# A change to a kernel

A Trainium2 kernel in raw Bass. Each change is traced through the code before it is run; then its result is given, and at the end why.

## The inputs

The reference program's inputs, by name, type and shape:

~~~text
x: float32 [6250, 128]
src: int32 [200000]
dst: int32 [200000]
edge_attr_16: float32 [200000, 16]
edge_weight: float32 [200000]
L0_gnn_w_q: float32 [128, 128]
L0_gnn_w_k: float32 [128, 128]
L0_gnn_w_v: float32 [128, 128]
L0_gnn_w_o: float32 [128, 128]
L0_gnn_b_o: float32 [128]
L1_gnn_W_rel: float32 [128, 128]
L1_gnn_b_rel: float32 [128]
L1_gnn_W_root: float32 [128, 128]
L2_gnn_W_self: float32 [2, 128, 128]
L2_gnn_b_self: float32 [2, 128]
L2_gnn_W_neigh: float32 [2, 128, 128]
L2_gnn_b_neigh: float32 [2, 128]
L2_gnn_layer_bias: float32 [2, 128]
L2_gnn_W_agg: float32 [128, 128]
L2_gnn_b_agg: float32 [128]
L3_gnn_W: float32 [4, 128, 32]
L3_gnn_a_l: float32 [4, 32, 1]
L3_gnn_a_r: float32 [4, 32, 1]
L3_gnn_bias: float32 [128]
~~~

## The kernel

This version passes the check below. Parts that the changes do not touch are left out, as marked.

~~~python
from contextlib import ExitStack
import concourse.bass as bass
from concourse import mybir
P = 128
N = 6250
E = 200000
D = 128
EDGE_ATTRS = 16
TILES = -(-E // P)
BLOCKS = -(-N // P)
GROUP = 7
GROUPS = BLOCKS // GROUP
TCOLS = -(-TILES // P)
AGG_W = 132
HEADS0, DH0 = 8, 16
HEADS3, DH3 = 4, 32
SCALE0 = DH0 ** -0.5
EPS = 1e-5
SLOPE = 0.2
ROW3 = HEADS3 * (DH3 + 2)
BIG = 1e38
PAIRS = BLOCKS * P // 2
BPAIRS = P // 2
HI2 = 2 * BLOCKS
SEG = HI2 + 2
NSEG = 3
ROUND = 16
BATCH = 8
CHUNK = P
BSTEPS = -(-(TILES + PAIRS) // ROUND) * ROUND
BROUNDS = BSTEPS // ROUND
BCHUNKS = -(-BSTEPS // CHUNK)
BCOLS = BCHUNKS * CHUNK
PER_LOOP = 2
LOOPS = (BCHUNKS - 1) // PER_LOOP
assert LOOPS * PER_LOOP == BCHUNKS - 1
BANK = 512
BANKS = 4
SLOTS = PAIRS + 2 * ROUND
FIELDS = 5
F_LO, F_Q, F_W, F_SIG, F_DST = range(FIELDS)
COUNTED, WEIGHTED, SIGMOID = range(NSEG)
KINDS = 4
R_CUR, R_NEXT, R_PREV, R_PLACE = range(KINDS)
WIN = 64
WSLOTS = WIN * P
WEDGES = WSLOTS - 1
WINDOWS = -(-E // WEDGES)
LAST_TILES = -(-(E - (WINDOWS - 1) * WEDGES + 1) // P)
TILES3 = (WINDOWS - 1) * WIN + LAST_TILES
STEPS3 = TILES3 + BLOCKS - 1
DEPTH = 3
ROWS3 = DEPTH * WIN
HALVES = P // WIN
TCOLS3 = -(-STEPS3 // P)
ROUNDS3 = (WINDOWS - 1) // DEPTH
PADN = E + 13000
RIGHT_N = P * 1664
STEP_KINDS = 5
S_ROW, S_CUR, S_NEXT, S_PREV, S_BLOCK = range(STEP_KINDS)
TAB_KINDS = 3
T_SRC, T_CARRY, T_PLACE = range(TAB_KINDS)
SUB = 8
HOTS = 2
assert ROUNDS3 * DEPTH == WINDOWS - 1 and HALVES * WIN == P and TCOLS3 * P >= WINDOWS * WIN
assert (TCOLS3 * HALVES - 1) * WEDGES + WSLOTS + 2 <= min(PADN, RIGHT_N + 2)
PAD_DST = 20000.0
assert GROUPS * GROUP == BLOCKS and TILES <= TCOLS * P
AGG2, HEADS = range(2)
PASSES = 2
L0, L1, L2A, L2B = range(4)
LAYER_SEG = (SIGMOID, COUNTED, WEIGHTED, WEIGHTED)
LAGS = (2, 1, 1, 1)
CRING = 3
ALU = mybir.AluOpType
ACT = mybir.ActivationFunctionType
AX = mybir.AxisListType.X
# ... lines 78 to 80 left out
DVE_ONLY = (mybir.EngineType.DVE,)
SP_ONLY = (mybir.EngineType.SP,)
PE_ONLY = (mybir.EngineType.PE,)
ACT_ONLY = (mybir.EngineType.Activation,)
def build(nc, x, src, dst, edge_attr, edge_weight, w, out):
    ctx = ExitStack()
    with ctx:
        def sb(name, shape, dt=F32):
            return ctx.enter_context(nc.sbuf_tensor(name, shape, dt))
        def sem(name):
            return ctx.enter_context(nc.semaphore(name))
        def dram(name, shape, dt=F32):
            return nc.dram_tensor(name, shape, dt, kind="Internal").ap()
# ... lines 94 to 107 left out
        X = sb("X", [P, BLOCKS, D])
        field = sb("field", [P, 2 * BLOCKS * D + 20608])
        H = field[:, 0:BLOCKS * D].rearrange("p (b f) -> p b f", f=D)
# ... lines 111 to 117 left out
        iota = sb("iota", [P, P])
        pidx = sb("pidx", [P, 1])
        ident = sb("ident", [P, P])
# ... lines 121 to 124 left out
        W_NAMES = ("q", "k", "v", "o", "rel", "root", "self0", "self1", "neigh0", "neigh1", "agg", "heads", "left", "right")
        B_NAMES = ("o", "rel", "self0", "neigh0", "layer0", "self1", "neigh1", "layer1", "agg", "out")
        params = sb("params", [P, len(W_NAMES) + len(B_NAMES), D])
        w_all = params[:, 0:len(W_NAMES), :]
        W = {k: w_all[:, i, :] for i, k in enumerate(W_NAMES)}
# ... lines 130 to 147 left out
        before = sb("before", [P, 3, BLOCKS])
# ... lines 149 to 170 left out
        def carve(base):
            at = [0]
            def piece(n):
                at[0] += n
                assert at[0] <= base.shape[-1], (at[0], base.shape)
                return base[:, at[0] - n:at[0]]
            return piece
        piece = carve(arena)
        attr_stage = piece(6 * P * EDGE_ATTRS)
        TR = piece(TCOLS * FIELDS * P).rearrange("p (c k e) -> p c k e", k=FIELDS, e=P)
        piece = carve(H2flat)
        edge_i = [piece(TCOLS * P).bitcast(I32) for _ in range(3)]
        flag_rows = piece(CHUNK)[0:BCHUNKS, :]
        tile_row, pair_row = (piece(2 * CHUNK)[0:BCHUNKS, :].rearrange("p (i s) -> p i s", i=2) for _ in range(2))
        pair_row_i = piece(KINDS * CHUNK)[0:BCHUNKS, :].bitcast(I32).rearrange("p (i s) -> p i s", i=KINDS)
        piece = carve(arena)
        evac = [piece(NSEG * ROUND * SEG).rearrange("p (w c) -> p w c", w=NSEG) for _ in range(2)]
        prod = [piece(BATCH * NSEG * SEG).rearrange("p (s c) -> p s c", s=BATCH) for _ in range(2)]
        place_hot = [piece(BATCH * P).rearrange("p (s c) -> p s c", s=BATCH) for _ in range(2)]
        step_stage = [piece(FIELDS * P).rearrange("p (k e) -> p k e", k=FIELDS) for _ in range(2)]
        step_tab = [piece(FIELDS * P).rearrange("p (k s) -> p k s", k=FIELDS) for _ in range(2)]
        piece = carve(arena)
        adj_in = [piece(BPAIRS * SEG).rearrange("p (g c) -> p g c", c=SEG) for _ in range(CRING)]
        piece = carve(work[:, :, :].rearrange("p i f -> p (i f)"))
        h_stage, yT, hT, vs, vsT, lin = ([piece(D) for _ in range(CRING)] for _ in range(6))
        kv = [piece(2 * D) for _ in range(CRING)]
        norm_b = [small[:, i, 0:12] for i in range(CRING)]
        head_score = [small[:, 3 + i, 0:HEADS0] for i in range(CRING)]
        piece = carve(arena)
        HT = piece(BLOCKS * ROW3).rearrange("p (b h f) -> p b h f", h=HEADS3, f=DH3 + 2)
        piece = carve(H2flat)
# ... lines 202 to 204 left out
        piece = carve(field[:, :])
        AGGX = piece((BLOCKS + 1) * AGG_W)
        AGG = AGGX[:, AGG_W:].rearrange("p (b f) -> p b f", f=AGG_W)
# ... lines 208 to 211 left out
        piece = carve(work[:, :, :].rearrange("p i f -> p (i f)"))
# ... lines 213 to 221 left out
        win_right = place_rows[0:WIN, 0:DEPTH * HEADS3, :].rearrange("p c e -> p (c e)").rearrange("p (i e h) -> p i e h", i=DEPTH, h=HEADS3)
        win_tab = cmp[:, 0:DEPTH * TAB_KINDS * WIN].rearrange("p (i k t) -> p i k t", i=DEPTH, k=TAB_KINDS)
        win_step = bank_rows[:, :, :, :].rearrange("p a k s -> p (a k s)")[:, 0:DEPTH * STEP_KINDS * WIN]\
            .rearrange("p (i k s) -> p i k s", i=DEPTH, k=STEP_KINDS)
        win_dst = small[:, :, :].rearrange("p i f -> p (i f)")[0:WIN, 0:DEPTH * (P + 2)].bitcast(I32)\
            .rearrange("p (i e) -> p i e", i=DEPTH)
        psum = ctx.enter_context(nc.psum_tensor("psum", [P, 8 * BANK], F32))
        ps = [psum[:, i * 2 * BANK:(i + 1) * 2 * BANK] for i in range(4)]
        banks = psum[:, 0:BANKS * BANK]
        ps_tab = [psum[:, 4 * BANK:5 * BANK], psum[:, 5 * BANK:5 * BANK + P]]
        ps_y = [psum[:, i * BANK:i * BANK + 2 * D] for i in range(CRING)]
        ps_t = psum[:, 3 * BANK:3 * BANK + D]
        ps_kv = psum[:, 4 * BANK:4 * BANK + 2 * D]
        ps_q = psum[:, 5 * BANK:5 * BANK + D]
        ps_o = psum[:, 6 * BANK:6 * BANK + D]
        ps_v = psum[:, 7 * BANK:7 * BANK + D]
        loaded_x = sem("loaded_x")
        loaded_edges = sem("loaded_edges")
        loaded_attr = [sem(f"loaded_attr{i}") for i in range(5)]
# ... lines 241 to 264 left out
        bank_rows_stored = sem("bank_rows_stored")
        bank_rows_loaded = sem("bank_rows_loaded")
        step_index_ready = sem("step_index_ready")
        bases_loaded = sem("bases_loaded")
        step_rows_landed = [sem(f"step_rows_landed{i}") for i in range(2)]
        chunk_open = sem("chunk_open")
        step_rows_shifted = sem("step_rows_shifted")
        step_rows_turned = sem("step_rows_turned")
        step_tab_ready = sem("step_tab_ready")
        banks_cleared = sem("banks_cleared")
        group_hot = sem("group_hot")
        batch_ready = sem("batch_ready")
        step_added = sem("step_added")
        pair_copied = sem("pair_copied")
        pairs_stored = [sem(f"pairs_stored{i}") for i in range(2)]
        adj_loaded = [sem(f"adj_loaded{i}") for i in range(CRING)]
        h_staged = sem("h_staged")
        h_turned = sem("h_turned")
        hT_copied = sem("hT_copied")
# ... lines 284 to 369 left out
        def tiled(a, width):
            yield slice(0, P), slice(0, fullc), a[0:fullc * P * P * width].rearrange("(c p e) -> p c e", p=P, e=P * width)
            yield slice(0, rest), fullc, a[fullc * P * P * width:full_tiles * P * width].rearrange("(p e) -> p e", e=P * width)
            yield slice(rest, rest + 1), fullc, a[full_tiles * P * width:].rearrange("(p e) -> p e", p=1)
        WLOADS = len(W) + len(bias)
        attr = edge_attr.rearrange("e a -> (e a)")
        EAW = P * EDGE_ATTRS
        LOGITS = TR[:, :, F_SIG, :]
        moments0 = cmp[:, 0:BLOCKS * 2].rearrange("p (b m) -> p b m", m=2)
        root0, scale0, shift0 = (cmp[:, BLOCKS * i:BLOCKS * (i + 1)] for i in (2, 3, 4))
        ATTR = [(slice(3 * i, 3 * i + 3), (i % 2) * 3 * EAW) for i in range(4)] + [(slice(12, 13), 0)]
        def grp_of(t, g):
            return t[:, bass.ds(g * GROUP, GROUP), :]
        def one(t, b):
            return t[:, b, :] if isinstance(b, int) else t[:, bass.ds(b, 1), :].rearrange("p a f -> p (a f)")
        def col(t, b):
            return t[:, b:b + 1] if isinstance(b, int) else t[:, bass.ds(b, 1)]
        def strided(a, first, *steps):
            return bass.AP(tensor=a.tensor, offset=first, ap=[list(s) for s in steps])
        def bank3(i):
            return psum[:, i * BANK:(i + 1) * BANK]
        ps_el, ps_alpha, ps_chain, ps_seam = (bank3(4 + i) for i in range(4))
        LAYER_H = ((H, H2), (H2, H), (H, H2), (H2, H))
        NB = BLOCKS
        def over_blocks(engine, layer, body):
            more = LAGS[layer]
            for b in range(CRING):
                body(b, b, 0)
            with engine.Fori(1, NB // CRING) as k:
                for j in range(CRING):
                    body(k * CRING + j, CRING + j, k)
            for b in range(NB - NB % CRING, NB + more):
                body(b, b, b // CRING)
        def ring(layer, j, back=0):
            return (layer * NB + j - back) % CRING
        TAB_LOADS = 7
        def span_of(a, w, n):
            view = strided(a, 0, [WEDGES, TCOLS3 * HALVES], [P, WIN], [1, n])
            return view[bass.ds(w, 1), :, :].rearrange("a p e -> (a p) e")
        def right_span(w):
            view = strided(right_edges, 0, [WEDGES * HEADS3, TCOLS3 * HALVES], [P * HEADS3, WIN], [1, P * HEADS3])
            return view[bass.ds(w, 1), :, :].rearrange("a p e -> (a p) e")
# ... lines 412 to 454 left out
            def load_banks(c, slot):
                sp.dma_start(bank_rows[:, slot, :, :],
                             bank_rows_d.rearrange("(a k) s -> a k s", a=1)[:, :, bass.ds(c * CHUNK, CHUNK)])\
                    .then_inc(bank_rows_loaded, 16)
# ... lines 459 to 492 left out
                def body(b, j, u):
                    if j >= NB:
                        return
                    n = b + layer * NB
                    slot = ring(layer, j)
                    sp.wait_ge(y_summed, n + 1)
                    at = b * (BPAIRS * SEG) + SEG
                    sp.dma_start(adj_in[slot].rearrange("p g c -> p (g c)"),
                                 rows_d[:, at:at + BPAIRS * SEG] if isinstance(b, int) else rows_d[:, bass.ds(at, BPAIRS * SEG)])\
                        .then_inc(adj_loaded[slot], 16)
# ... lines 503 to 511 left out
            def load_tab(w, i):
                sp.dma_start(win_tab[:, i, :, :].rearrange("p k t -> p (k t)"),
                             tab_d[bass.ds(w, 1), :, :, :].rearrange("a p k t -> (a p) (k t)")).then_inc(tab_loaded[i], 16)
                sp.dma_start(win_step[0:1, i, :, :],
                             step_d.rearrange("(a k) s -> a k s", a=1)[:, :, bass.ds(w * WIN, WIN)]).then_inc(step_loaded[i], 16)
            def load_edges(w, i):
                sp.dma_start(win_dst[:, i, :], span_of(dst_pad, w, P + 2)).then_inc(edges_loaded[i], 16)
                sp.dma_start(win_logw[:, i, :], span_of(logw_pad, w, P)).then_inc(edges_loaded[i], 16)
            def load_right(w, i):
                sp.dma_start(win_right[:, i, :, :].rearrange("p e h -> p (e h)"),
                             right_span(w)).then_inc(right_loaded[i], 16)
# ... lines 523 to 539 left out
            def reload(k, i, ahead, inputs):
                w = k * DEPTH + i
                sp.wait_ge(row_added, w * WIN + (WIN + ADDED3))
                sp.sem_inc(window_open, 1)
                sp.wait_ge(block_copied, w * WIN + (WIN + COPIED3))
                sp.sem_inc(window_open, 1)
                load_tab(w + ahead, i)
                if inputs:
                    load_edges(w + ahead, i)
                    load_right(w + ahead, i)
# ... lines 550 to 564 left out
        def _(pool):
# ... lines 566 to 629 left out
            def store_tab(kind, t):
                pool.dma_start(tab_w[:, :, :, kind, :].rearrange("e c h t -> e (c h) t"), t.rearrange("e (w t) -> e w t", t=WIN))\
                    .then_inc(tab_stored, 16)
# ... lines 633 to 659 left out
            for w_ in range(WINDOWS):
                pool.indirect_dma_start(out=right0[:, w_, :], out_offset=None, in_=right_table,
                                        in_offset=bass.IndirectOffsetOnAxis(ap=dst0[:, w_:w_ + 1], axis=0),
                                        bounds_check=BLOCKS * P - 1, oob_is_err=False).then_inc(right0_loaded, 16)
            pool.wait_ge(heads_stored, 16 * GROUPS)
            def gather_rows(k, i, n):
                pool.wait_ge(tab_loaded[i], k * 16 + 16)
                for t in range(n):
                    if t % SUB == 0:
                        pool.wait_ge(row_added, k * ROWS3 + (i * WIN + min(t + SUB, n)))
                        pool.sem_inc(window_open, 1)
                    pool.indirect_dma_start(out=rows3[:, (i * WIN + t) * ROW3:(i * WIN + t + 1) * ROW3], out_offset=None, in_=head_table,
                                            in_offset=bass.IndirectOffsetOnAxis(ap=win_tab[:, i, T_SRC, t:t + 1].bitcast(I32), axis=0))\
                        .then_inc(rows_landed[i], 16)
# ... lines 674 to 678 left out
        def _(act):
# ... lines 680 to 683 left out
            def root_of(g):
                act.wait_ge(norm_sum, g + (GROUPS + 1))
                act.activation(small[:, 3, 0:GROUP], moments[:, :, 1], ACT.Sqrt, bias=epst[:, 0:1]).then_inc(norm_root, 1)
            def normalise(g):
                act.wait_ge(norm_scaled, g + (GROUPS + 1))
                for j in range(GROUP):
                    ins = act.activation(one(H, g * GROUP + j), one(X, g * GROUP + j), ACT.Relu,
                                         bias=small[:, 5, j:j + 1], scale=small[:, 4, j:j + 1])
                ins.then_inc(normed, 1)
            def stage_group(g, p, ready, base):
                act.wait_ge(ready, g + (base + 1) if p == HEADS else g * GROUP + (base + GROUP))
                act.wait_ge(lin_transposed, g + (GROUPS * p + 1))
                at = g * GROUP
                src_ = H[:, at:at + GROUP, 0:D] if isinstance(g, int) else H[:, bass.ds(at, GROUP), 0:D]
                act.copy(stage, src_).then_inc(lin_staged, 1)
            def copy_turned(g, p):
                act.wait_ge(lin_transposed, g + (GROUPS * p + 2))
                act.wait_ge(lin_product, g + (GROUPS * p + 1))
                act.copy(turned.rearrange("p j f -> p (j f)"), ps[0][:, 0:GROUP * D]).then_inc(lin_turned, 1)
            def turn_agg2():
                stage_group(0, AGG2, block_written, NB)
# ... lines 705 to 715 left out
            def turn_heads():
                with act.Fori(0, GROUPS) as g:
                    stage_group(g, HEADS, normed, GROUPS)
                    copy_turned(g, HEADS)
# ... lines 720 to 722 left out
            with act.Fori(0, GROUPS) as g:
                for j in range(GROUP):
                    b = bass.ds(g * GROUP + j, 1)
                    ins = act.activation(one(H, g * GROUP + j), one(X, g * GROUP + j),
                                         ACT.Relu, bias=shift0[:, b], scale=scale0[:, b])
                ins.then_inc(normed, 1)
            act.wait_ge(logits_ready, 5)
            act.activation(TR[:, :, F_SIG, :], LOGITS, ACT.Sigmoid).then_inc(sigmoid_ready, 1)
            act.activation(small[:, 3, 0:1], epst[:, 0:1], ACT.Sqrt).then_inc(sqrt_loaded, 1)
            act.wait_ge(sqrt_loaded, 1)
            def take_tab(c, slot):
                act.wait_ge(step_rows_turned, c + 1)
                act.copy(step_tab[slot][:, 0:4, :], ps_tab[0].rearrange("p (k s) -> p k s", k=4))
                act.copy(step_tab[slot][:, 4, :], ps_tab[1]).then_inc(step_tab_ready, 1)
            def copy_pairs(k, n):
                for j in range(n):
                    slot, at = j // CHUNK, j % CHUNK
                    if at == 0:
                        act.wait_ge(bank_rows_loaded, k * (16 * PER_LOOP) + 16 * (slot + 1))
                        act.sem_inc(chunk_open, 1)
                    if j % 4 == 0:
                        _, bank = nc.values_load_multi_w_load_instructions(
                            bank_rows[0:1, slot, R_PREV, at:at + 4], engines=ACT_ONLY, min_val=0, max_val=(BANKS - 1) * BANK,
                            skip_runtime_bounds_check_because="a bank is one of BANKS by construction")
                        _, place = nc.values_load_multi_w_load_instructions(
                            bank_rows[0:1, slot, R_PLACE, at:at + 4], engines=ACT_ONLY, min_val=0, max_val=(ROUND - 1) * SEG,
                            skip_runtime_bounds_check_because="a round passes fewer than ROUND pairs by construction")
                    half = j // ROUND % 2
                    if j % ROUND == 0:
                        act.wait_ge(pairs_stored[half], k * (16 * NSEG * PER_LOOP * CHUNK // ROUND // 2)
                                    + 16 * NSEG * (j // ROUND // 2 + 1))
                    act.wait_ge(step_added, k * (PER_LOOP * CHUNK) + (j + ADDED0))
                    act.wait_ge(pair_copied, k * (PER_LOOP * CHUNK) + (j + COPIED0))
                    act.copy(evac[half][:, :, bass.ds(place[j % 4], SEG)],
                             banks[:, bass.ds(bank[j % 4], NSEG * SEG)].rearrange("p (w c) -> p w c", w=NSEG)).then_inc(pair_copied, 1)
                    if at == CHUNK * 3 // 4 and not isinstance(k, int):
                        take_tab(k * PER_LOOP + slot + 1, (slot + 1) % 2)
# ... lines 760 to 763 left out
            copy_pairs(LOOPS, BSTEPS - LOOPS * PER_LOOP * CHUNK)
            act.wait_ge(step_added, BSTEPS + ADDED0)
            act.wait_ge(logw_clipped, 1)
            act.activation(logw_t, logw_t, ACT.Ln).then_inc(logw_ready, 1)
            act.wait_ge(logw_ready, 1)
            act.dma_start(logw_pad[1:1 + E].rearrange("(p e) -> p e", p=125), logw_t).then_inc(logw_stored, 16)
            def blocks_of(layer):
                source, target = LAYER_H[layer]
                lag = LAGS[layer]
                def stage_block(b, j):
                    if layer == L0:
                        act.wait_ge(normed, GROUPS)
                    elif layer == L2B:
                        act.wait_ge(block_written, b + 1)
                    else:
                        act.wait_ge(block_normed, b + ((layer - 1) * NB + 1 + CRING))
                    act.copy(h_stage[ring(layer, j)], one(source, b)).then_inc(h_staged, 1)
                def body(b, j, u):
                    n = b + layer * NB
                    if j == 0:
                        stage_block(0, 0)
                    if layer == L0 and 1 <= j <= NB:
                        act.wait_ge(kvq_ready, n)
                        act.copy(kv[ring(layer, j, 1)], ps_kv).then_inc(kv_copied, 1)
                    if j < NB:
                        act.wait_ge(h_turned, n + 1)
                        act.copy(hT[ring(layer, j)], ps_t).then_inc(hT_copied, 1)
                    if layer == L0 and j == lag:
                        act.wait_ge(tab_stored, 32)
# ... lines 793 to 802 left out
                    if layer == L0 and 1 <= j <= NB:
                        act.wait_ge(vs_turned, n)
                        act.copy(vsT[ring(layer, j, 1)], ps_v).then_inc(vsT_copied, 1)
                over_blocks(act, layer, body)
            for layer in range(4):
# ... lines 808 to 812 left out
            def weights(k, i, n):
                w = k * DEPTH + i
                act.wait_ge(exponents_ready, w + 1)
                act.activation(score[0:n, :, :], score[0:n, :, :], ACT.Exp).then_inc(alphas_ready, 1)
                act.wait_ge(alphas_turned, w + 1)
                act.copy(alpha[:, :, 0:n], ps_alpha[:, 0:HEADS3 * WIN].rearrange("p (h t) -> p h t", h=HEADS3)[:, :, 0:n])\
                    .then_inc(alphas_copied, 1)
            def copy_blocks(k, i, first, n):
                w = k * DEPTH + i
                act.wait_ge(step_loaded[i], k * 16 + 16)
                act.sem_inc(window_open, 1)
                for j in range(n):
# ... lines 825 to 833 left out
                    act.wait_ge(block_copied, w * WIN + (j + COPIED3))
                    act.copy(AGGX[:, bass.ds(at[j % 4], AGG_W)], banks[:, bass.ds(bank[j % 4], AGG_W)]).then_inc(block_copied, 1)
            act.sem_inc(block_copied, COPIED3)
            act.wait_ge(lin_used, GROUPS * PASSES + 1)
# ... lines 838 to 845 left out
            last_bank = (BLOCKS - 1) % BANKS * BANK
            act.copy(AGG[:, BLOCKS - 1, :], banks[:, last_bank:last_bank + AGG_W]).then_inc(block_copied, 1)
        @block.tensor
        def _(pe):
# ... lines 850 to 854 left out
            pe.wait_ge(tiles_counted, 1)
            pe.matmul(ps[3][0:BCHUNKS, 0:1], tri[0:BCHUNKS, 0:BCHUNKS], tile_row[:, 0, CHUNK - 1:CHUNK], start=True, stop=True)\
                .then_inc(tiles_summed, 1)
            pe.wait_ge(tile_row_ready, 1)
            pe.transpose(ps[3][:, BANK:BANK + BCHUNKS], tile_row[:, 1, :], ident[0:BCHUNKS, 0:BCHUNKS]).then_inc(tile_row_turned, 1)
            def turn_step_rows(c, slot):
                pe.wait_ge(step_rows_shifted, c + 1)
                if not (isinstance(c, int) and c == 0):
                    pe.wait_ge(step_tab_ready, c)
                for i in range(FIELDS):
                    mm = pe.transpose(ps_tab[i // 4][:, i % 4 * P:(i % 4 + 1) * P], step_stage[slot][:, i, :], ident[:, :])
                mm.then_inc(step_rows_turned, 1)
            def add_steps(k, n):
                for j in range(n):
                    slot, at = j // CHUNK, j % CHUNK
                    if at == 0:
                        pe.wait_ge(bank_rows_loaded, k * (16 * PER_LOOP) + 16 * (slot + 1))
                        pe.sem_inc(chunk_open, 1)
                    if j % 4 == 0:
                        _, cur = nc.values_load_multi_w_load_instructions(
                            bank_rows[0:1, slot, R_CUR, at:at + 4], engines=PE_ONLY, min_val=0, max_val=(BANKS - 1) * BANK,
                            skip_runtime_bounds_check_because="a bank is one of BANKS by construction")
                        _, after = nc.values_load_multi_w_load_instructions(
                            bank_rows[0:1, slot, R_NEXT, at:at + 4], engines=PE_ONLY, min_val=0, max_val=(BANKS - 1) * BANK,
                            skip_runtime_bounds_check_because="a bank is one of BANKS by construction")
                    pe.wait_ge(pair_copied, k * (PER_LOOP * CHUNK) + (j - 1 + COPIED0))
                    pe.matmul(banks[:, bass.ds(after[j % 4], 2)], zero_b[:, :], zero_b[:, 0:2], start=True, stop=True,
                              skip_group_check=True)
                    if j % BATCH == 0:
                        pe.wait_ge(batch_ready, k * (PER_LOOP * CHUNK // BATCH) + (j // BATCH + 1))
                    buf = j // BATCH % 2
                    pe.matmul(banks[:, bass.ds(cur[j % 4], NSEG * SEG)], place_hot[buf][:, j % BATCH, :], prod[buf][:, j % BATCH, :],
                              start=False, stop=True, skip_group_check=True).then_inc(step_added, 1)
                    if at == CHUNK // 2 and not isinstance(k, int):
                        turn_step_rows(k * PER_LOOP + slot + 1, (slot + 1) % 2)
            turn_step_rows(0, 0)
            pe.wait_ge(banks_cleared, 1)
            pe.matmul(banks[:, 0:2], zero_b[:, :], zero_b[:, 0:2], start=True, stop=True, skip_group_check=True)
            with pe.Fori(0, LOOPS) as k:
                add_steps(k, PER_LOOP * CHUNK)
            add_steps(LOOPS, BSTEPS - LOOPS * PER_LOOP * CHUNK)
            pe.wait_ge(loaded_w, 16 * WLOADS)
            pe.wait_ge(pair_copied, BSTEPS + COPIED0)
            def blocks_of(layer):
                source = LAYER_H[layer][0]
                lag = LAGS[layer]
                def wait_source(hi):
                    if layer == L2B:
                        pe.wait_ge(block_written, hi + 1)
                    elif layer != L0:
                        pe.wait_ge(block_normed, (layer - 1) * NB + hi + 1 + CRING)
                    elif hi == 0:
                        pe.wait_ge(normed, GROUPS)
                def sums(j, first, end):
                    slot = ring(layer, j)
                    for hi in range(first, end):
                        if j == 0:
                            wait_source(hi)
                        mm = pe.matmul(ps_y[slot][:, 0:D], source[:, hi, :], adj_in[slot][:, :, 2 * hi:2 * hi + 2],
                                       start=(hi == 0), stop=(hi == NB - 1))
                    return mm
                def products_of(n, j):
# ... lines 917 to 926 left out
                    if layer == L1:
                        pe.matmul(ps_o, yT[back], W["rel"], start=True, stop=False)
                        pe.matmul(ps_o, hT[back], W["root"], start=False, stop=True).then_inc(o_ready, 1)
                    else:
                        i = layer - L2A
                        pe.matmul(ps_q, hT[back], W[f"self{i}"], start=True, stop=True)
                        pe.matmul(ps_o, yT[back], W[f"neigh{i}"], start=True, stop=True).then_inc(o_ready, 1)
                def body(b, j, u):
# ... lines 935 to 946 left out
                    if j < NB:
                        pe.wait_ge(h_staged, n + 1)
                        pe.wait_ge(hT_copied, n + DONE0)
                        pe.transpose(ps_t, h_stage[slot], ident[:, :]).then_inc(h_turned, 1)
                        mm = sums(j, NB // 2, NB)
                        if layer == L0:
                            mm = pe.matmul(ps_y[slot][:, D:2 * D], ones[:, :], adj_in[slot][:, :, HI2:SEG], start=True, stop=True)
                        mm.then_inc(y_summed, 1)
                    if layer == L0 and 1 <= j <= NB:
                        pe.wait_ge(vs_ready, n)
                        pe.wait_ge(vsT_copied, n - 1 + DONE0)
                        pe.transpose(ps_v, vs[ring(layer, j, 1)], ident[:, :]).then_inc(vs_turned, 1)
                over_blocks(pe, layer, body)
            def transposes(g, p):
                pe.wait_ge(lin_staged, g + (GROUPS * p + 2))
                pe.wait_ge(lin_turned, g + (GROUPS * p + 1))
                for j in range(GROUP):
                    mm = pe.transpose(ps[0][:, j * D:(j + 1) * D], stage[:, j, :], ident[:, :])
                mm.then_inc(lin_transposed, 1)
            def products(g, p, weights):
                pe.wait_ge(lin_turned, g + (GROUPS * p + 2))
                pe.wait_ge(lin_used, g + (GROUPS * p + 1))
                for i, m in enumerate(weights):
                    n = m.shape[-1]
                    for j in range(GROUP):
                        mm = pe.matmul(ps[1 + i][:, j * n:(j + 1) * n], turned[:, j, :], m[:, :], start=True, stop=True)
                    if p == HEADS and i == 0:
                        mm.then_inc(head_values, 1)
                mm.then_inc(lin_product, 1)
            def linear(p, weights):
                with pe.Fori(0, GROUPS) as g:
                    transposes(g, p)
                    products(g, p, weights)
            def starts():
                pe.wait_ge(cnt_ready, 1)
                pe.matmul(ps[2][:, 0:BLOCKS], tri[:, :], cnt[:, :], start=True, stop=True)
                pe.matmul(ps[2][:, BANK:BANK + BLOCKS], ones[:, :], cnt[:, :], start=True, stop=True).then_inc(starts_summed, 1)
            def tables():
                flat = psum[:, :]
                pe.wait_ge(passed_ready, 1)
                n = TCOLS3 * (BLOCKS - 1)
                for first in range(0, n, BANK):
                    mm = pe.matmul(ps[3][:, first:min(n, first + BANK)], ones[:, :], cmp[:, first:min(n, first + BANK)], start=True, stop=True)
                mm.then_inc(passed_summed, 1)
                pe.wait_ge(src_ready, 1)
                for c in range(TCOLS3):
                    mm = pe.transpose(flat[:, c * P:(c + 1) * P], turned_t[:, c * P:(c + 1) * P], ident[:, :])
                mm.then_inc(src_turned, 1)
                pe.wait_ge(carry_mask_ready, 1)
                for c in range(TCOLS3):
                    at = 4 * BANK + c * P
                    mm = pe.transpose(flat[:, at:at + P], src_t[:, c * P:(c + 1) * P], ident[:, :])
                mm.then_inc(carry_mask_turned, 1)
                pe.wait_ge(tab_src_ready, 1)
                pe.wait_ge(tab_carry_ready, 1)
            def places():
                pe.wait_ge(place_shifted, 1)
                pe.wait_ge(yT_copied, 4 * NB + YT0)
                pe.wait_ge(hT_copied, 4 * NB + DONE0)
                for c in range(TCOLS3):
                    mm = pe.transpose(psum[:, c * P:(c + 1) * P], place_rows[:, c, :], ident[:, :])
                mm.then_inc(place_turned, 1)
                pe.wait_ge(tab_place_ready, 1)
            tables()
# ... lines 1011 to 1021 left out
            def turn_window(k, i, n):
# ... lines 1023 to 1026 left out
                for h in range(HEADS3):
                    mm = pe.transpose(ps_el[0:n, h * P:(h + 1) * P], tiles[:, :, h], ident[:, :])
                mm.then_inc(scores_turned, 1)
                pe.wait_ge(carries_ready, w + 1)
                pe.sem_inc(window_open, 1)
# ... lines 1032 to 1050 left out
            def add_rows(k, i, tiles, steps, first=0):
# ... lines 1052 to 1054 left out
                for t in range(0, steps, SUB):
# ... lines 1056 to 1065 left out
                    for j in range(t, min(steps, t + SUB)):
# ... lines 1067 to 1080 left out
                        pe.matmul(banks[:, bass.ds(cur[j % 4], AGG_W)], hot3[:, t // SUB % HOTS, j % SUB, :],
                                  rows3[:, bass.ds(row[j % 4], ROW3)].rearrange("p (h f) -> p h f", h=HEADS3)[:, :, 0:DH3 + 1],
                                  start=False, stop=True, skip_group_check=True).then_inc(row_added, 1)
            with pe.Fori(0, ROUNDS3) as k:
                for i in range(DEPTH):
# ... lines 1086 to 1091 left out
        def _(dve):
            done = [0]
            class Chain:
                def __init__(self, per=0, g=None, first=0):
                    self.base, self.n, self.per, self.g = done[0] - per * first, 0, per, g
                def then(self, ins):
                    ins.then_inc(ve, 1)
                    self.n += 1
                    if self.g is None:
                        done[0] += 1
                        dve.wait_ge(ve, self.base + self.n)
                    else:
                        dve.wait_ge(ve, self.g * self.per + (self.base + self.n))
                def close(self, rounds=GROUPS):
                    assert self.n == self.per
                    done[0] += self.per * rounds
            def bc(a, n):
                return a.rearrange("p (j a) -> p j a", a=1).to_broadcast([P, a.shape[-1], n])
            def grp(t, g, w=D):
                return t[:, bass.ds(g * GROUP, GROUP), 0:w]
            def pg(i, w=D):
                return ps[i][:, 0:GROUP * w].rearrange("p (j f) -> p j f", f=w)
            def rowbc(t):
                return t.rearrange("p (a f) -> p a f", a=1).to_broadcast([P, GROUP, D])
# ... lines 1116 to 1133 left out
            def by_tile(a):
                return a.rearrange("p (c e) -> p c e", e=P)
# ... lines 1136 to 1150 left out
            dve.sem_inc(tile_rows_ready, 1)
            def stats_of(first, end):
                with dve.Fori(first, end) as g:
                    c = Chain(3, g, first)
# ... lines 1155 to 1181 left out
                def in_rounds(a):
                    return a.rearrange("p (r s) -> p r s", s=ROUND)
# ... lines 1184 to 1218 left out
                    dve.sem_inc(norm_scaled, GROUPS)
            c = Chain()
            dve.wait_ge(loaded_w, 16 * WLOADS)
            for i in range(2):
                c.then(dve.tensor_tensor(bsum[:, i, :], bias[f"self{i}"][:, :], bias[f"neigh{i}"][:, :], ALU.add))
                c.then(dve.tensor_tensor(bsum[:, i, :], bsum[:, i, :], bias[f"layer{i}"][:, :], ALU.add))
            dve.wait_ge(tile_rows_stored, 32)
            for i in range(2):
                c.then(dve.memset(evac[i], 0.0))
                c.then(dve.memset(prod[i][:, :, HI2:SEG], 0.0))
                c.then(dve.memset(prod[i][:, :, SEG + HI2:2 * SEG], 0.0))
            dve.sem_inc(banks_cleared, 2)
            def shift_rows(c_, slot, u=0):
                dve.wait_ge(step_rows_landed[slot], 16 if isinstance(c_, int) else u * 16 + 16)
                for i, field in enumerate((F_Q, F_DST)):
                    t = step_stage[slot][:, field, :]
                    ins = dve.tensor_scalar(t, t, col(step_off[:, i, :], c_), None, ALU.add)
                ins.then_inc(step_rows_shifted, 1)
            def make_steps(k, n):
                for i in range(n // BATCH):
                    slot, at = i * BATCH // CHUNK, i * BATCH % CHUNK
                    hot, pr, tab = place_hot[i % 2], prod[i % 2], step_tab[slot]
                    if at == 0:
                        dve.wait_ge(step_tab_ready, k * PER_LOOP + (slot + 1))
                    dve.wait_ge(step_added, k * (PER_LOOP * CHUNK) + (i * BATCH - BATCH + ADDED0))
                    def per_step(field, m):
                        return tab[:, field, at:at + BATCH].rearrange("p (s a) -> p s a", a=1).to_broadcast([P, BATCH, m])
                    def counting(m):
                        return iota[:, 0:m].rearrange("p (a m) -> p a m", a=1).to_broadcast([P, BATCH, m])
                    first = pr[:, :, 0:HI2]
                    dve.tensor_tensor(first, counting(HI2), per_step(F_Q, HI2), ALU.is_equal).then_inc(group_hot, 1)
                    dve.tensor_tensor(hot, counting(P), per_step(F_LO, P), ALU.is_equal)
                    dve.tensor_tensor(pr[:, :, 2 * SEG + HI2:3 * SEG], counting(2), per_step(F_DST, 2), ALU.is_equal)
                    dve.wait_ge(group_hot, k * (PER_LOOP * CHUNK // BATCH) + (i + 1))
                    for seg, field in ((WEIGHTED, F_W), (SIGMOID, F_SIG)):
                        ins = dve.tensor_tensor(pr[:, :, seg * SEG:seg * SEG + HI2], first, per_step(field, HI2), ALU.mult)
                    ins.then_inc(batch_ready, 1)
                    if at == CHUNK // 4 and not isinstance(k, int):
                        shift_rows(k * PER_LOOP + slot + 1, (slot + 1) % 2, k + slot)
            shift_rows(0, 0)
            with dve.Fori(0, LOOPS) as k:
                make_steps(k, PER_LOOP * CHUNK)
            make_steps(LOOPS, BSTEPS - LOOPS * PER_LOOP * CHUNK)
            def tables():
                c = Chain()
                nb = BLOCKS - 1
                def by3(a):
                    return a.rearrange("p (c e) -> p c e", c=TCOLS3)
                def over(a, n):
                    return a.rearrange("p (c a) -> p c a", a=1).to_broadcast([P, a.shape[-1], n])
                def under(a, n):
                    return a.rearrange("p (a b) -> p a b", a=1).to_broadcast([P, n, a.shape[-1]])
# ... lines 1271 to 1313 left out
            def blocks_of(layer):
                source, target = LAYER_H[layer]
                lag = LAGS[layer]
                def normalise(c, m, at, b):
                    dve.wait_ge(block_normed, m + 1)
                    dve.sem_inc(norm_stats, 1)
                    c.then(dve.bn_stats(at[:, 0:6], one(X, b)))
                    dve.sem_inc(norm_stats, 1)
                    c.then(dve.bn_aggr(at[:, 6:8], at[:, 0:6]))
                    dve.sem_inc(block_sum, 1)
                    dve.wait_ge(block_root, m + 1)
                    c.then(dve.reciprocal(at[:, 9:10], at[:, 8:9]))
                    c.then(dve.scalar_tensor_tensor(out=at[:, 10:11], in0=at[:, 6:7], scalar=-1.0, in1=at[:, 9:10],
                                                    op0=ALU.mult, op1=ALU.mult))
                    dve.sem_inc(block_scaled, 1)
# ... lines 1329 to 1365 left out
                def take_sums(c, n, b, s):
                    dve.wait_ge(y_summed, n + 1 + SUMMED0)
                    if layer == L0:
                        c.then(dve.tensor_tensor(yT[s], ps_y[s][:, D:2 * D], ident[:, :], ALU.mult))
                        c.then(dve.tensor_reduce(col(cnt, b), yT[s], AX, ALU.add))
                    if layer in (L0, L1):
                        c.then(dve.tensor_copy(yT[s], ps_y[s][:, 0:D]))
                    else:
                        dve.wait_ge(hT_copied, n + 1 + DONE0)
                        c.then(dve.tensor_tensor(yT[s], ps_y[s][:, 0:D], hT[s], ALU.add))
                    dve.sem_inc(yT_copied, 1)
                PER = CRING * {L0: 5 + 6 + 3, L1: 6 + 1, L2A: 4 + 1, L2B: 3 + 1}[layer]
# ... lines 1378 to 1414 left out
            def shift_places():
                c = Chain()
                dve.wait_ge(place_landed, 16 * TCOLS3)
                c.then(dve.tensor_tensor(place_rows[:, :, :], place_rows[:, :, :],
                                         step_low[:, :].rearrange("p (c a) -> p c a", a=1).to_broadcast([P, TCOLS3, P]), ALU.add))
                c.then(dve.memset(right0[:, :, :], 0.0))
                dve.sem_inc(right0_ready, 1)
                dve.sem_inc(place_shifted, 1)
            def places():
                c = Chain()
                dve.wait_ge(place_turned, 1)
                c.then(dve.tensor_copy(place_t[:, :], psum[:, 0:TCOLS3 * P]))
                dve.sem_inc(tab_place_ready, 1)
# ... lines 1428 to 1433 left out
            def products(p, g):
                dve.wait_ge(lin_product, g + (GROUPS * p + 2))
# ... lines 1436 to 1479 left out
                def heads_of(a):
                    return a.rearrange("p (a e) -> p a e", a=1).to_broadcast([n, HEADS3, a.shape[-1]])
# ... lines 1482 to 1505 left out
                def forward(source):
                    c.then(dve.tensor_tensor_scan(fwd_f[0:n, :], keep[:, 0:HEADS3 * P], source[0:n, :], -BIG, ALU.min, ALU.max))
                def backward():
                    c.then(dve.tensor_tensor_scan(bwd_f[0:n, ::-1], keep[:, 1:HEADS3 * P + 1][:, ::-1], fwd_f[0:n, ::-1], -BIG,
                                                  ALU.min, ALU.max))
# ... lines 1511 to 1538 left out
            def right0_of(w, n):
                return right0[0:n, w, :] if isinstance(w, int) else right0[0:n, bass.ds(w, 1), :].rearrange("p a h -> p (a h)")
# ... lines 1541 to 1555 left out
            OPS = 26
# ... lines 1557 to 1587 left out
def kernel(**inputs):
# ... lines 1589 to 1591 left out
    def a(name):
        return np.asarray(inputs[name])
# ... lines 1594 to 1608 left out
    aps = {k: nc.dram_tensor(f"in_{k}", v.shape, mybir.dt.from_np(v.dtype), kind="ExternalInput").ap()
           for k, v in arrays.items()}
    out = nc.dram_tensor("out", (N, D), F32, kind="ExternalOutput").ap()
# ... lines 1612 to 1615 left out
~~~

## The check

Each version is built for the chip and then run in the instruction-level simulator with its race detector on. The run must end, and the outputs must be finite and agree with the reference within bounds. A version can fail by a data race, a semaphore race, a deadlock, NaN or inf, wrong values, a read of memory that it has not written, or a refusal by the build. The simulator fills memory that was never written with NaN and refuses most reads of bytes that still belong to an earlier tile.

## Change 1, to the kernel above

~~~diff
--- before.py
+++ after.py
@@ -38,7 +38,10 @@
 BANKS = 4
 SLOTS = PAIRS + 2 * ROUND
 FIELDS = 5
-F_LO, F_Q, F_W, F_SIG, F_DST = range(FIELDS)
+F_LO, F_Q, F_DST, F_W, F_SIG = range(FIELDS)
+PLAIN = 3
+PARTS = 3
+TAB_FIELDS = PLAIN + 2 * PARTS
 COUNTED, WEIGHTED, SIGMOID = range(NSEG)
 KINDS = 4
 R_CUR, R_NEXT, R_PREV, R_PLACE = range(KINDS)
@@ -185,10 +188,12 @@
         pair_row_i = piece(KINDS * CHUNK)[0:BCHUNKS, :].bitcast(I32).rearrange("p (i s) -> p i s", i=KINDS)
         piece = carve(arena)
         evac = [piece(NSEG * ROUND * SEG).rearrange("p (w c) -> p w c", w=NSEG) for _ in range(2)]
-        prod = [piece(BATCH * NSEG * SEG).rearrange("p (s c) -> p s c", s=BATCH) for _ in range(2)]
-        place_hot = [piece(BATCH * P).rearrange("p (s c) -> p s c", s=BATCH) for _ in range(2)]
+        prod = [piece(BATCH * (1 + 2 * PARTS) * SEG // 2).bitcast(BF16).rearrange("p (c s) -> p c s", s=BATCH) for _ in range(2)]
+        place_hot = [piece(BATCH * P // 2).bitcast(BF16).rearrange("p (c s) -> p c s", s=BATCH) for _ in range(2)]
         step_stage = [piece(FIELDS * P).rearrange("p (k e) -> p k e", k=FIELDS) for _ in range(2)]
-        step_tab = [piece(FIELDS * P).rearrange("p (k s) -> p k s", k=FIELDS) for _ in range(2)]
+        step_tab = [piece(TAB_FIELDS * P // 2).bitcast(BF16).rearrange("p (k s) -> p k s", k=TAB_FIELDS) for _ in range(2)]
+        iota_b = piece(P * BATCH // 2).bitcast(BF16).rearrange("p (c s) -> p c s", s=BATCH)
+        step_rest = piece(2 * P).rearrange("p (k s) -> p k s", k=2)
         piece = carve(arena)
         adj_in = [piece(BPAIRS * SEG).rearrange("p (g c) -> p g c", c=SEG) for _ in range(CRING)]
         piece = carve(work[:, :, :].rearrange("p i f -> p (i f)"))
@@ -228,7 +233,7 @@
         psum = ctx.enter_context(nc.psum_tensor("psum", [P, 8 * BANK], F32))
         ps = [psum[:, i * 2 * BANK:(i + 1) * 2 * BANK] for i in range(4)]
         banks = psum[:, 0:BANKS * BANK]
-        ps_tab = [psum[:, 4 * BANK:5 * BANK], psum[:, 5 * BANK:5 * BANK + P]]
+        ps_tab = [psum[:, 4 * BANK:4 * BANK + PLAIN * P], psum[:, 5 * BANK:5 * BANK + 2 * P]]
         ps_y = [psum[:, i * BANK:i * BANK + 2 * D] for i in range(CRING)]
         ps_t = psum[:, 3 * BANK:3 * BANK + D]
         ps_kv = psum[:, 4 * BANK:4 * BANK + 2 * D]
@@ -271,6 +276,8 @@
         step_rows_shifted = sem("step_rows_shifted")
         step_rows_turned = sem("step_rows_turned")
         step_tab_ready = sem("step_tab_ready")
+        step_parts_taken = sem("step_parts_taken")
+        part_ready = sem("part_ready")
         banks_cleared = sem("banks_cleared")
         group_hot = sem("group_hot")
         batch_ready = sem("batch_ready")
@@ -732,8 +739,8 @@
             act.wait_ge(sqrt_loaded, 1)
             def take_tab(c, slot):
                 act.wait_ge(step_rows_turned, c + 1)
-                act.copy(step_tab[slot][:, 0:4, :], ps_tab[0].rearrange("p (k s) -> p k s", k=4))
-                act.copy(step_tab[slot][:, 4, :], ps_tab[1]).then_inc(step_tab_ready, 1)
+                act.copy(step_tab[slot][:, PLAIN:PLAIN + 2, :], ps_tab[1].rearrange("p (k s) -> p k s", k=2))
+                act.copy(step_tab[slot][:, 0:PLAIN, :], ps_tab[0].rearrange("p (k s) -> p k s", k=PLAIN)).then_inc(step_tab_ready, 1)
             def copy_pairs(k, n):
                 for j in range(n):
                     slot, at = j // CHUNK, j % CHUNK
@@ -861,8 +868,10 @@
                 pe.wait_ge(step_rows_shifted, c + 1)
                 if not (isinstance(c, int) and c == 0):
                     pe.wait_ge(step_tab_ready, c)
+                    pe.wait_ge(step_parts_taken, c)
                 for i in range(FIELDS):
-                    mm = pe.transpose(ps_tab[i // 4][:, i % 4 * P:(i % 4 + 1) * P], step_stage[slot][:, i, :], ident[:, :])
+                    at = i % PLAIN * P
+                    mm = pe.transpose(ps_tab[i // PLAIN][:, at:at + P], step_stage[slot][:, i, :], ident[:, :])
                 mm.then_inc(step_rows_turned, 1)
             def add_steps(k, n):
                 for j in range(n):
@@ -883,8 +892,14 @@
                     if j % BATCH == 0:
                         pe.wait_ge(batch_ready, k * (PER_LOOP * CHUNK // BATCH) + (j // BATCH + 1))
                     buf = j // BATCH % 2
-                    pe.matmul(banks[:, bass.ds(cur[j % 4], NSEG * SEG)], place_hot[buf][:, j % BATCH, :], prod[buf][:, j % BATCH, :],
-                              start=False, stop=True, skip_group_check=True).then_inc(step_added, 1)
+                    hot, pr = place_hot[buf][:, :, j % BATCH], prod[buf][:, :, j % BATCH]
+                    pe.matmul(banks[:, bass.ds(cur[j % 4], NSEG * SEG)], hot, pr[:, 0:NSEG * SEG],
+                              start=False, stop=True, skip_group_check=True)
+                    for part in range(1, PARTS):
+                        at = (1 + 2 * part) * SEG
+                        mm = pe.matmul(banks[:, SEG:][:, bass.ds(cur[j % 4], 2 * SEG)], hot, pr[:, at:at + 2 * SEG],
+                                       start=False, stop=True, skip_group_check=True)
+                    mm.then_inc(step_added, 1)
                     if at == CHUNK // 2 and not isinstance(k, int):
                         turn_step_rows(k * PER_LOOP + slot + 1, (slot + 1) % 2)
             turn_step_rows(0, 0)
@@ -1225,8 +1240,8 @@
             dve.wait_ge(tile_rows_stored, 32)
             for i in range(2):
                 c.then(dve.memset(evac[i], 0.0))
-                c.then(dve.memset(prod[i][:, :, HI2:SEG], 0.0))
-                c.then(dve.memset(prod[i][:, :, SEG + HI2:2 * SEG], 0.0))
+                c.then(dve.memset(prod[i], 0.0))
+            c.then(dve.tensor_copy(iota_b, iota[:, :].rearrange("p (c s) -> p c s", s=1).to_broadcast([P, P, BATCH])))
             dve.sem_inc(banks_cleared, 2)
             def shift_rows(c_, slot, u=0):
                 dve.wait_ge(step_rows_landed[slot], 16 if isinstance(c_, int) else u * 16 + 16)
@@ -1234,25 +1249,36 @@
                     t = step_stage[slot][:, field, :]
                     ins = dve.tensor_scalar(t, t, col(step_off[:, i, :], c_), None, ALU.add)
                 ins.then_inc(step_rows_shifted, 1)
+            def split_parts(chunk, slot):
+                tab = step_tab[slot]
+                whole = ps_tab[1].rearrange("p (k s) -> p k s", k=2)
+                dve.wait_ge(step_tab_ready, chunk + 1)
+                dve.tensor_tensor(step_rest, whole, tab[:, PLAIN:PLAIN + 2, :], ALU.subtract).then_inc(step_parts_taken, 1)
+                dve.wait_ge(step_parts_taken, chunk + 1)
+                dve.tensor_copy(tab[:, PLAIN + 2:PLAIN + 4, :], step_rest).then_inc(part_ready, 1)
+                dve.wait_ge(part_ready, chunk * 3 + 1)
+                dve.tensor_tensor(step_rest, step_rest, tab[:, PLAIN + 2:PLAIN + 4, :], ALU.subtract).then_inc(part_ready, 1)
+                dve.wait_ge(part_ready, chunk * 3 + 2)
+                dve.tensor_copy(tab[:, PLAIN + 4:PLAIN + 6, :], step_rest).then_inc(part_ready, 1)
+                dve.wait_ge(part_ready, chunk * 3 + 3)
             def make_steps(k, n):
                 for i in range(n // BATCH):
                     slot, at = i * BATCH // CHUNK, i * BATCH % CHUNK
                     hot, pr, tab = place_hot[i % 2], prod[i % 2], step_tab[slot]
                     if at == 0:
-                        dve.wait_ge(step_tab_ready, k * PER_LOOP + (slot + 1))
+                        split_parts(k * PER_LOOP + slot, slot)
                     dve.wait_ge(step_added, k * (PER_LOOP * CHUNK) + (i * BATCH - BATCH + ADDED0))
                     def per_step(field, m):
-                        return tab[:, field, at:at + BATCH].rearrange("p (s a) -> p s a", a=1).to_broadcast([P, BATCH, m])
-                    def counting(m):
-                        return iota[:, 0:m].rearrange("p (a m) -> p a m", a=1).to_broadcast([P, BATCH, m])
-                    first = pr[:, :, 0:HI2]
-                    dve.tensor_tensor(first, counting(HI2), per_step(F_Q, HI2), ALU.is_equal).then_inc(group_hot, 1)
-                    dve.tensor_tensor(hot, counting(P), per_step(F_LO, P), ALU.is_equal)
-                    dve.tensor_tensor(pr[:, :, 2 * SEG + HI2:3 * SEG], counting(2), per_step(F_DST, 2), ALU.is_equal)
+                        return tab[:, field, at:at + BATCH].rearrange("p (a s) -> p a s", a=1).to_broadcast([P, m, BATCH])
+                    first = pr[:, 0:HI2, :]
+                    dve.tensor_tensor(first, iota_b[:, 0:HI2, :], per_step(F_Q, HI2), ALU.is_equal).then_inc(group_hot, 1)
+                    dve.tensor_tensor(hot, iota_b, per_step(F_LO, P), ALU.is_equal)
+                    dve.tensor_tensor(pr[:, SIGMOID * SEG + HI2:(SIGMOID + 1) * SEG, :], iota_b[:, 0:2, :], per_step(F_DST, 2), ALU.is_equal)
                     dve.wait_ge(group_hot, k * (PER_LOOP * CHUNK // BATCH) + (i + 1))
-                    for seg, field in ((WEIGHTED, F_W), (SIGMOID, F_SIG)):
-                        ins = dve.tensor_tensor(pr[:, :, seg * SEG:seg * SEG + HI2], first, per_step(field, HI2), ALU.mult)
-                    ins.then_inc(batch_ready, 1)
+                    parts = pr[:, SEG:, :].rearrange("p (k c) s -> p k c s", c=SEG)[:, :, 0:HI2, :]
+                    dve.tensor_tensor(parts, first.rearrange("p (a c) s -> p a c s", a=1).to_broadcast([P, 2 * PARTS, HI2, BATCH]),
+                                      tab[:, PLAIN:, at:at + BATCH].rearrange("p k (a s) -> p k a s", a=1)
+                                      .to_broadcast([P, 2 * PARTS, HI2, BATCH]), ALU.mult).then_inc(batch_ready, 1)
                     if at == CHUNK // 4 and not isinstance(k, int):
                         shift_rows(k * PER_LOOP + slot + 1, (slot + 1) % 2, k + slot)
             shift_rows(0, 0)
~~~

### Trace

1. Hunks in order.
   - Field order becomes F_LO 0, F_Q 1, F_DST 2, F_W 3, F_SIG 4. PLAIN=3, PARTS=3, TAB_FIELDS=9 are new.
   - Arena carve: `prod`, `place_hot` and `step_tab` become bf16 with the step innermost; `iota_b` and `step_rest` are new.
   - `ps_tab` holds 3 fields in bank 4 and 2 in bank 5.
   - Semaphores `step_parts_taken` and `part_ready` are added.
   - ACT `take_tab` copies bank 5, then bank 4.
   - PE `turn_step_rows` gains a wait and new indices; `add_steps` issues three matmuls per step.
   - DVE: full memsets of `prod`, a fill of `iota_b`, `split_parts`, and rewritten batch operations.

2. Does the arena fit? BLOCKS=49, HI2=98, SEG=100, TCOLS=13. The untouched carve takes 6·128·16=12288 plus 13·5·128=8320, giving 20608 words. The new carve takes evac 2·4800=9600, prod 2·2800 to 15200, place_hot 2·512 to 16224, step_stage 2·640 to 17504, step_tab 2·576 to 18656, iota_b 512 to 19168 and step_rest 256 to 19424. That is below 20608, and `piece` asserts it. The prod view has 5600 bf16 elements = 700·8, and step_tab has 1152 = 9·128. All of them divide.

3. Who else owns those bytes? TR spans 12288..20608, so prod, iota_b and step_rest overlap it. The DVE fills follow `dve.wait_ge(tile_rows_stored, 32)`. ACT writes step_tab only after `step_rows_turned`, which depends on shift_rows, and DVE issues that after the same wait. Later, adj_in covers 0..19200, now including 32 words of step_rest. The last step_rest access is in split_parts(36, 0), before the last batch_ready, and PE needs that for its last step_added. The opening adj_in load lines are left out; its 0..19008 part already had to lie behind the same DVE batches, and nothing printed orders step_rest later than those.

4. Are the transposed fields in the right place? In PE, `i // PLAIN` and `i % PLAIN * P` give i=0,1,2 at bank 4 offsets 0,128,256 and i=3,4 at bank 5 offsets 0,128. ACT copies bank 5 to tab[3:5] and bank 4 to tab[0:3]. The shift names F_Q and F_DST, now stage rows 1 and 2. Both the TR writers and this reader use field names wherever printed. Lines that fill TR are partly left out.

5. Can PE overwrite bank 5 before DVE reads it? For c=0 there is no wait, and none is needed. For c=1 (k=0, slot=0, j=64), PE waits step_tab_ready 1 and step_parts_taken 1. DVE's first subtract of chunk 0 gives parts_taken 1 and is the last reader of bank 5. A middle trip, k=7 slot 1, turns chunk 16 with both waits at 16, reached by chunk 15's subtract. The last turn is chunk 36, waiting for 36. DVE starts its read after `step_tab_ready, chunk + 1`, which ACT increments on the second copy; ScalarE is a strict FIFO. DVE and ACT therefore do not meet in bank 4 or 5, and the Trainium skill's PSUM page makes that bank separation the requirement. This closes.

6. Does a new wait form a cycle? DVE at chunk c+1 wants step_tab_ready c+2, from ACT after step 96 of chunk c. ACT needs PE's turn at step 64, and PE needs shift_rows at batch offset 32 plus parts_taken c+1. DVE produced both while on chunk c, before any of those steps. LOOPS=18: the integer tail is 4704−4608=96 steps, and split_parts(36,0) expects part_ready 109, 110, 111; 36 chunks left 108. The counts agree.

7. Are DVE's own dependences covered? In split_parts the subtract is followed by `wait_ge(step_parts_taken, chunk + 1)`. The copy, the in-place subtract and the last copy each increment part_ready, and waits at +1, +2, +3 follow. Thus the VectorE warning about an unfenced read-after-write is respected. `first` is written with group_hot and waited for before the multiply. iota_b is filled through `c.then`, which waits on ve. Each new semaphore has one incrementing engine.

8. Could ACT overwrite step_tab too soon? take_tab(c+1) writes the other slot at step 96 of chunk c. That slot's readers were chunk c−1's batches, finished before batch_ready of chunk c, which PE waited on before the step_added that ACT waited on. DVE's writes to rows 5..8 of the slot also precede those batches. Closed by that chain.

9. Is the multiply's layout right? `pr[:, SEG:, :]` is 600 columns, viewed as 6×100 and cut to 98. tab rows 3..8 are W0, S0, W1, S1, W2, S2. Segment 1 gets W0, 2 gets S0, 3 and 4 get part 1, 5 and 6 part 2. PE uses at=(1+2·1)·100=300 and 500, each with 200 columns. They go to `banks[:, SEG:]` at cur, so cur+100..cur+300: WEIGHTED, then SIGMOID. With cur=1536, 1536+200=1736 fits the 1948-wide view, and 300 columns stay in the 512-column bank. Columns 298,299 hold the F_DST match; the same columns in parts 1 and 2 are zero from the memset and never written, since the multiply stops at 98.

10. Are the operands legal? The multiply has three free dimensions on each operand, and the vector operand page describes this layout as three 3-D patterns. The split reads PSUM through one input only. Matmul inputs are both bf16 with a 16-byte step, output fp32 in PSUM. bf16 starts are even-byte. `BF16` would be defined in lines 78–80, left out; the diff uses it without adding it. A narrowing bitcast of a column slice has contiguous inner elements.

11. Does bf16 spoil a comparison? F_LO is 0..127, exact. F_Q is compared to 0..97 and F_DST to 0,1. Integers up to 256 are exact in bf16 and rounding is monotone, so an integer outside the range cannot round into it. Weight and sigmoid have three 8-bit significands, covering fp32's 24 bits; products with 0 or 1 are exact, and sums are fp32.

12. Does accumulation still work? The start=True matmul clears the `after` bank's bits. The first start=False matmul overwrites or adds over 300 columns, setting bits, and parts 1 and 2 add onto 200 of them. step_added rides on the last matmul, and matmuls complete in program order, so DVE's reuse of prod and ACT's evacuation stay behind all three.

13. Forecast: no fault follows from printed lines. The riskiest new access is DVE's direct read of `ps_tab[1]`, closed by `pe.wait_ge(step_parts_taken, c)`. The remaining doubt is a builder rule on the bf16 views, or a hidden user of the old field order. A pass is expected.

Verdict before the run: it passes the check (chance of passing: 84 in 100).

### Result

The version deadlocked.

~~~text
DeadlockException: Deadlock detected!
simulate(): machine quiescent with 10 timeline(s) still parked — deadlock:
  The program has branches, so an instruction said to be still to come may never run.
  Core 0: ACT is stuck at I-4335 (TensorCopy, kernel.py:742): step_rows_turned (Sem139) is 1 and must be >= 2. Everything found on this core that adds to it has run; PE I-14731 (Matmult, kernel.py:874) is the last in program order.
  Core 0: PL is stuck at I-981 (RegisterMove, just before kernel.py:633): step_rows_turned (Sem139) is 1 and must be >= 2. Everything found on this core that adds to it has run; PE I-14731 (Matmult, kernel.py:874) is the last in program order.
  Core 0: SP is stuck at I-238 (EventSemaphore, just before kernel.py:487): pair_copied (Sem147) is 99 and must be >= 114. ACT I-2409 (TensorCopy, kernel.py:763) adds 1 on each pass of its loop, and ACT is stuck in that loop at I-4335; 351 more instructions would add to it.
  Core 0: DVE is stuck at I-33510 (TensorTensor, kernel.py:1274): step_added (Sem146) is 115 and must be >= 120. PE I-14788 (Matmult, kernel.py:900) adds 1 on each p
~~~

## Trying a fix

ACT waits in `take_tab` for `step_rows_turned` 2 and finds 1. `pair_copied` 99 and `step_added` 115 show that execution went past step 64, where PE should have turned chunk 1. The guard `if at == CHUNK // 2` asks for 64, but the new loop over `part` assigns `at = (1 + 2 * part) * SEG`, leaving 500 after part 2. The guard is evaluated while building and is now false for every step, so only `turn_step_rows(0, 0)` is emitted. PL waits for the same count, SP for `pair_copied` 114, DVE for `step_added` 120; the message is cut there. The repair must leave the chunk position intact. Renaming the column offset does so at its source. The `at` in `turn_step_rows` belongs to that function and cannot disturb the caller.

~~~diff
--- before.py
+++ after.py
@@ -897,6 +897,6 @@
                               start=False, stop=True, skip_group_check=True)
                     for part in range(1, PARTS):
-                        at = (1 + 2 * part) * SEG
-                        mm = pe.matmul(banks[:, SEG:][:, bass.ds(cur[j % 4], 2 * SEG)], hot, pr[:, at:at + 2 * SEG],
+                        lo = (1 + 2 * part) * SEG
+                        mm = pe.matmul(banks[:, SEG:][:, bass.ds(cur[j % 4], 2 * SEG)], hot, pr[:, lo:lo + 2 * SEG],
                                        start=False, stop=True, skip_group_check=True)
                     mm.then_inc(step_added, 1)
~~~

With `lo`, `at` stays `j % CHUNK`, so each looped chunk emits one turn at step 64: 36 in the loops plus the first. ACT's wait at step 96 is then met. The turn waits for counts that DVE and ACT produced at the start of the current chunk, so no cycle appears. No space or count changes. Later chunks, the PSUM reuse and the later stages run for the first time and could expose a hidden fault, though the traced counts agree. Chance of passing: 88 in 100.

The patched version passed the check.

The run confirms that the renaming to `lo` ends the deadlock and that no second fault lay behind it in the simulator; the patched version was not run on a chip. It cures the fault and gives up nothing of the change; no other printed place needs mending. The forecast's "produced at the start of the current chunk" is false of ACT: its `step_tab_ready` count for a turn comes at step 96 of the preceding chunk, or from the first `take_tab`. Of the two counts from DVE, only `step_parts_taken` comes at the start of the chunk; `step_rows_shifted` comes with the batch at step 32.

## Why change 1 failed

The deciding rule is Python name binding at build time, seen in the code: an `if` in the builder reads whatever value its name last received in that function, and when it is false no instruction is traced. Before the change nothing between the top of a step and the guard assigned `at`. A chip would hang too, since the code then contains no instruction that could raise the semaphore further.

The trace in hindsight. Step 5 went wrong. It said "For c=1 (k=0, slot=0, j=64), PE waits step_tab_ready 1 and step_parts_taken 1", assuming that the guard still saw the step index. Step 6 built its cycle argument on the same call, "ACT needs PE's turn at step 64". Step 9 even computed `at` as 300 and 500 but used these only as column offsets. Evaluating the guard just below with the last of them would have shown the turn missing.

Step 13's "no fault follows from printed lines" was false: the new assignment and the guard are both printed. Its "A pass is expected" rested on a turn that is never emitted; in the patched version that turn is emitted.

To carry over. When a change assigns a name in a function of a kernel builder, look for every later read of that name in the function and evaluate each guard with the new value. A guard that decides whether an instruction is emitted can silently remove the only increment another engine waits for.
